# A change to a kernel

A Trainium2 kernel in Tile for eight cores. Each change is traced through the code before it is run; then its result is given, and at the end why.

## The inputs

From the reference program:

~~~python
kernel_name = 'mk_vit_tower_d1_tok_img1024_r4_e7ac50'
~~~

The reference program's inputs, by name, type and shape, before any split over the cores:

~~~text
x: bfloat16 [4, 1, 1024, 256]
L0_tok_W1: bfloat16 [256, 128]
L0_tok_b1: bfloat16 [128]
L0_tok_W2: bfloat16 [128, 1]
L0_tok_b2: bfloat16 [1]
L0_attn_ln1_g: bfloat16 [256]
L0_attn_ln1_b: bfloat16 [256]
L0_attn_ln2_g: bfloat16 [256]
L0_attn_ln2_b: bfloat16 [256]
L0_attn_att_mix_k: bfloat16 [1, 1, 256]
L0_attn_att_mix_v: bfloat16 [1, 1, 256]
L0_attn_att_mix_r: bfloat16 [1, 1, 256]
L0_attn_time_decay: bfloat16 [256]
L0_attn_time_first: bfloat16 [256]
L0_attn_Wk: bfloat16 [256, 256]
L0_attn_Wv: bfloat16 [256, 256]
L0_attn_Wr: bfloat16 [256, 256]
L0_attn_Wo: bfloat16 [256, 256]
L0_attn_ffn_mix_k: bfloat16 [1, 1, 256]
L0_attn_ffn_mix_r: bfloat16 [1, 1, 256]
L0_attn_Wk_ffn: bfloat16 [1024, 256]
L0_attn_Wr_ffn: bfloat16 [256, 256]
L0_attn_Wv_ffn: bfloat16 [256, 1024]
L0_ffn_Wg: bfloat16 [256, 1]
L0_ffn_Wq: bfloat16 [256, 256]
L0_ffn_Wk: bfloat16 [256, 256]
L0_ffn_Wv: bfloat16 [256, 256]
L0_ffn_Wo: bfloat16 [256, 256]
~~~

## The kernel

This version passes the check below.

~~~python
from contextlib import ExitStack
import numpy as np
import concourse.bass as bass
from concourse import mybir
from concourse.replica_groups import get_cc_xor_peer_info
F32 = mybir.dt.float32
F32R = mybir.dt.float32r
BF = mybir.dt.bfloat16
F16 = mybir.dt.float16
I32 = mybir.dt.int32
ALU = mybir.AluOpType
ACT = mybir.ActivationFunctionType
AX = mybir.AxisListType
ALL = [list(range(8))]
EPS = 1e-5
NEG = -1e38
TIE = 1e-30
def input_shard_spec():
    return {"x": (("core_a", "core_b"), None, None, None)}
def _core_consts():
    c = np.zeros((8, 128, 16), np.float32)
    for r in range(8):
        half = r & 1
        c[r, :, 0] = half
        c[r, :, 1] = 0.0 if half else NEG
        c[r, :, 2] = 0.0 if half else TIE
        c[r, :, 3] = TIE if half else 0.0
        if half:
            c[r, :, 4 + r - 1] = 1.0
        c[r, :, 12] = 256.0 * half
        c[r, :, 13] = -256.0 * half
        c[r, 16::32, 14] = 16.0
    return c
def kernel(tc, ins, outs):
    nc = tc.nc
    v, s, g, pe = nc.vector, nc.scalar, nc.gpsimd, nc.tensor
    x = ins["x"]
    out = outs[0].rearrange("b t c -> (b t) c")
    W = {k: a for k, a in ins.items()}
    tri = np.triu(np.ones((128, 128), np.float32), 1) * TIE
    ident = np.eye(128, dtype=np.float32)
    ramp = np.tile((511 - np.arange(512, dtype=np.float32))[None], (128, 1))
    iota = np.tile(np.arange(512, dtype=np.float32)[None], (128, 1))
    slotid = np.zeros((128, 4), np.float32)
    for st in range(4):
        slotid[:, st] = st * 128 + np.arange(128)
    sc_np = np.concatenate([ident, tri, ramp, iota, slotid], 1)
    sconst_d = nc.inline_tensor(sc_np, name="sconst")
    cconst_d = nc.inline_tensor(_core_consts(), name="cconst")
    pid = nc.sync.partition_id()
    half = pid & 1 if hasattr(pid, "__and__") else pid % 2
    with (
        tc.sbuf_pool(name="sb", bufs=1) as sb,
        tc.sbuf_pool(name="wk", bufs=2) as wk,
        ExitStack() as tc_stack,
    ):
        SHARE = {"z": "z", "z2": "z", "tok": "z", "xn": "xn", "xn2": "xn", "d1": "d", "d2": "d", "kr": "kr", "th2": "kr",
                 "ks": "ks", "base": "ks",
                 "C": "C", "big": "C", "vs": "vs", "lb": "vs", "th": "th", "Lr": "th", "X": "X", "PT": "X"}
        LATE = {"C", "big", "P", "kT", "qT", "selT", "rrow", "fin0", "fin1", "fin2", "fin3", "mqp", "mkp", "rcv16", "Vt"}
        for a_, b_ in (("xk", "xk2"), ("xr", "xr2")):
            for e_ in "hl":
                SHARE[a_ + e_] = SHARE[b_ + e_] = a_ + e_
        def T(shape, dt=F32, name=None):
            return (wb if name in LATE else sb).tile(shape, dt, name=name, tag=SHARE.get(name, name))
        def R(shape, dt, tag, bufs=2):
            return (wa if tag in SCAN else wk).tile(shape, dt, tag=tag, name=tag, bufs=bufs)
        SCAN = {"amin", "amax", "e2b", "e2", "AB", "D"}
        early = ExitStack()
        ps1 = ExitStack()
        pp_ = ps1.enter_context(tc.psum_pool(name="ps", bufs=8))
        wa = early.enter_context(tc.sbuf_pool(name="wa", bufs=1))
        def PS(shape=(128, 512), dt=F32):
            return pp_.tile(list(shape), dt, tag="ps", name="ps")
        xt = T([128, 4, 256], BF, "xt")
        nc.sync.dma_start(out=xt[:], in_=x[0, 0, bass.ds(half * 512, 512), :].rearrange("(t p) c -> p t c", p=128))
        xh = T([1, 256], BF, "xh")
        nc.sync.dma_start(out=xh[:], in_=x[0, 0, bass.ds(half * 511, 1), :])
        cc_ = T([128, 16], F32, "cc")
        nc.sync.dma_start(out=cc_[:], in_=cconst_d[bass.ds(pid, 1), :, :].rearrange("o p c -> (o p) c"))
        sc_ = T([128, 128 + 128 + 512 + 512 + 4], F32, "sc")
        nc.scalar.dma_start(out=sc_[:], in_=sconst_d[:, :])
        idf = sc_[:, 0:128]
        tri_ = sc_[:, 128:256]
        ramp_ = sc_[:, 256:768]
        iota_ = sc_[:, 768:1280]
        slotid_ = sc_[:, 1280:1284]
        vrow = T([22, 128], BF, "vrow")
        names = ["ln1_g", "ln1_b", "att_mix_k", "att_mix_v", "att_mix_r", "time_decay", "time_first",
                 "ln2_g", "ln2_b", "ffn_mix_k", "ffn_mix_r"]
        for i, n in enumerate(names):
            a = W["L0_attn_" + n]
            a = a[:] if len(a.shape) == 1 else a[0, 0, :]
            nc.scalar.dma_start(out=vrow[2 * i:2 * i + 2, :], in_=a.rearrange("(t p) -> t p", p=128))
        def load_w(name, rows, cols, eng):
            t = T([128, rows // 128, cols], BF, "w_" + name)
            eng.dma_start(out=t[:], in_=W[name].rearrange("(t p) c -> p t c", p=128))
            return t
        wk_n = load_w("L0_attn_Wk", 256, 256, nc.sync)
        wv_n = load_w("L0_attn_Wv", 256, 256, nc.sync)
        wr_n = load_w("L0_attn_Wr", 256, 256, nc.sync)
        wo_n = load_w("L0_attn_Wo", 256, 256, nc.sync)
        wkf_n = load_w("L0_attn_Wk_ffn", 1024, 256, nc.sync)
        wrf_n = load_w("L0_attn_Wr_ffn", 256, 256, nc.sync)
        wvf_n = load_w("L0_attn_Wv_ffn", 256, 1024, nc.sync)
        mq_n = load_w("L0_ffn_Wq", 256, 256, nc.sync)
        mk_n = load_w("L0_ffn_Wk", 256, 256, nc.sync)
        mv_n = load_w("L0_ffn_Wv", 256, 256, nc.sync)
        mo_n = load_w("L0_ffn_Wo", 256, 256, nc.sync)
        wg_row = T([1, 256], BF, "wg_row")
        nc.sync.dma_start(out=wg_row[:], in_=W["L0_ffn_Wg"].rearrange("c o -> o c"))
        half_m = cc_[:, 0:1]
        neg_m = cc_[:, 1:2]
        sel8 = cc_[:, 4:12]
        idb = T([128, 128], BF, "idb")
        v.tensor_copy(idb[:], idf)
        ones_b = T([128, 128], BF, "ones_b")
        g.memset(ones_b[:], 1.0)
        ones_f = T([128, 128], F32, "ones_f")
        g.memset(ones_f[:], 1.0)
        vp = PS((128, 22), BF)
        pe.transpose(vp[:], vrow[:], idb[0:22, 0:22])
        V = T([128, 22], F32, "V")
        v.tensor_copy(V[:], vp[:])
        def vec(n):
            i = names.index(n)
            return V[:, 2 * i:2 * i + 2]
        omm = T([128, 5, 2], F32, "omm")
        for i, n in enumerate(["att_mix_k", "att_mix_v", "att_mix_r", "ffn_mix_k", "ffn_mix_r"]):
            v.tensor_scalar(omm[:, i, :], vec(n), -1.0, 1.0, ALU.mult, ALU.add)
        negw = T([128, 2], F32, "negw")
        s.activation(negw[:], vec("time_decay"), ACT.Exp)
        w_ = T([128, 2], F32, "w_")
        v.tensor_scalar(w_[:], negw[:], -1.0, None, ALU.mult)
        u_ = vec("time_first")
        gm = T([128, 2], F32, "gm")
        v.tensor_scalar(gm[:], vec("ln1_g"), half_m, None, ALU.mult)
        bm = T([128, 2], F32, "bm")
        v.tensor_scalar(bm[:], vec("ln1_b"), half_m, None, ALU.mult)
        def transpose_w(nat, ot, it, name):
            t = T([128, it, ot * 128], BF, name)
            blocks = [(i, o) for i in range(it) for o in range(ot)]
            for b0 in range(0, len(blocks), 8):
                blk = blocks[b0:b0 + 8]
                p = PS((128, len(blk) * 128), BF)
                for k, (i, o) in enumerate(blk):
                    pe.transpose(p[:, k * 128:(k + 1) * 128], nat[:, o, i * 128:(i + 1) * 128], idb[:])
                flat = t[:].rearrange("p i o -> p (i o)")
                nc.any.tensor_copy(flat[:, b0 * 128:(b0 + len(blk)) * 128], p[:])
            return t
        wkT = transpose_w(wk_n, 2, 2, "wkT")
        wvT = transpose_w(wv_n, 2, 2, "wvT")
        wrT = transpose_w(wr_n, 2, 2, "wrT")
        def rsqrt(o, i):
            n = o.shape[-1]
            a = R([128, n], F32, f"rq_a{n}")
            y0 = R([128, n], I32, f"rq_i{n}")
            t1 = R([128, n], F32, f"rq_t{n}")
            v.tensor_scalar(a[:], i, EPS, None, ALU.add)
            v.tensor_scalar(y0[:], a[:].bitcast(I32), -0.5, 1597463007.0, ALU.mult, ALU.add)
            y = y0[:].bitcast(F32)
            for it in range(3):
                v.tensor_tensor(t1[:], y, y, ALU.mult)
                v.scalar_tensor_tensor(t1[:], t1[:], -0.5, a[:], ALU.mult, ALU.mult)
                v.scalar_tensor_tensor(o if it == 2 else y, t1[:], 1.5, y, ALU.add, ALU.mult)
        def stats(src, n, mv, st):
            for t in range(n):
                v.bn_stats(st[:, t, :], src(t))
                v.bn_aggr(mv[:, t, :], st[:, t, :])
        mv1 = T([128, 5, 2], F32, "mv1")
        g.memset(mv1[:], 1.0)
        st1 = T([128, 5, 6], F32, "st1")
        stats(lambda t: xt[:, t, :], 4, mv1, st1)
        v.bn_stats(st1[0:1, 4, :], xh[:])
        v.bn_aggr(mv1[0:1, 4, :], st1[0:1, 4, :])
        rs1 = T([128, 5], F32, "rs1")
        rsqrt(rs1[:], mv1[:, :, 1])
        t5 = T([128, 5], F32, "t5")
        v.tensor_tensor(t5[:], rs1[:], rs1[:], ALU.mult)
        v.tensor_tensor(t5[:], t5[:], mv1[:, :, 1], ALU.mult)
        rz = T([128, 5], F32, "rz")
        rsqrt(rz[:], t5[:])
        v.tensor_tensor(rz[:], rz[:], rs1[:], ALU.mult)
        z = T([128, 4, 256], F32, "z")
        for t in range(4):
            v.tensor_scalar(z[:, t, :], xt[:, t, :], mv1[:, t, 0:1], rz[:, t:t + 1], ALU.subtract, ALU.mult)
        zh = T([1, 256], F32, "zh")
        v.tensor_scalar(zh[:], xh[:], mv1[0:1, 4, 0:1], rz[0:1, 4:5], ALU.subtract, ALU.mult)
        X = T([128, 4, 256], F32, "X")
        for t in range(4):
            g.tensor_scalar(X[:, t, :], xt[:, t, :], mv1[:, t, 0:1], rs1[:, t:t + 1], ALU.subtract, ALU.mult)
        def to_channels(src, dst, gv, bv):
            for ct in range(2):
                p = PS()
                for t in range(4):
                    pe.transpose(p[:, t * 128:(t + 1) * 128], src[:, t, ct * 128:(ct + 1) * 128], idf)
                s.activation(dst[:, ct, 1:513], p[:], ACT.Identity, bias=bv[:, ct:ct + 1], scale=gv[:, ct:ct + 1])
        xn = T([128, 2, 513], F32, "xn")
        to_channels(z, xn, vec("ln1_g"), vec("ln1_b"))
        for ct in range(2):
            p = PS((128, 1))
            pe.transpose(p[:], zh[:, ct * 128:(ct + 1) * 128], idf[0:1, 0:1])
            s.activation(xn[:, ct, 0:1], p[:], ACT.Identity, bias=bm[:, ct:ct + 1], scale=gm[:, ct:ct + 1])
        def diff(xn_, name):
            d = T([128, 2, 512], F32, name)
            for ct in range(2):
                g.tensor_tensor(d[:, ct, :], xn_[:, ct, 0:512], xn_[:, ct, 1:513], ALU.subtract)
            return d
        def mix(xn_, d, i, name):
            hi = T([128, 2, 512], BF, name + "h")
            lo = T([128, 2, 512], BF, name + "l")
            for ct in range(2):
                xm = R([128, 512], F32, "xm", 4)
                v.scalar_tensor_tensor(xm[:], d[:, ct, :], omm[:, i, ct:ct + 1], xn_[:, ct, 1:513], ALU.mult, ALU.add)
                s.copy(hi[:, ct, :], xm[:])
                g.tensor_tensor(lo[:, ct, :], xm[:], hi[:, ct, :], ALU.subtract)
            return hi, lo
        def proj(hl, wT, m):
            p = PS()
            n = 0
            for ct in range(2):
                for a in hl:
                    pe.matmul(p[:], lhsT=wT[:, ct, m * 128:(m + 1) * 128], rhs=a[:, ct, :], start=n == 0, stop=n == 3)
                    n += 1
            return p
        d1 = diff(xn, "d1")
        xk = mix(xn, d1, 0, "xk")
        xv = mix(xn, d1, 1, "xv")
        xr = mix(xn, d1, 2, "xr")
        kp = [proj(xk, wkT, m) for m in range(2)]
        ks = T([128, 2, 512], F32, "ks")
        for ct in range(2):
            s.copy(ks[:, ct, :], kp[ct][:])
        pend = T([128, 2], F32, "pend")
        kr = T([128, 2, 512], F32, "kr")
        for ct in range(2):
            v.scalar_tensor_tensor(kr[:, ct, :], ramp_, w_[:, ct:ct + 1], ks[:, ct, :], ALU.mult, ALU.add)
            v.reduce_max(pend[:, ct:ct + 1], kr[:, ct, :], axis=AX.X)
        pall = T([128, 8, 2], F32, "pall")
        with tc.collective(replica_groups=ALL, shared_outs=[pall[:]], sems=1) as cc:
            inc = cc.remote_dma_broadcast_einops(pall[:], pend[:], remote_sem=cc.sems[0], repeat="R p f -> S p R f")
            cc.wait_inc(cc.sems[0], inc, acquire=[pall[:]])
        vs = T([128, 2, 512], F32, "vs")
        for ct in range(2):
            p = proj(xv, wvT, ct)
            s.copy(vs[:, ct, :], p[:])
        npend = T([128, 2], F32, "npend")
        v.tensor_scalar(npend[:], pend[:], -1.0, None, ALU.mult)
        ab = T([128, 2, 2], F32, "ab")
        for ct in range(2):
            ek = R([128, 512], F32, "ek")
            s.activation(ek[:], kr[:, ct, :], ACT.Exp, bias=npend[:, ct:ct + 1], accum_out=ab[:, 1, ct:ct + 1])
            ek2 = R([128, 512], F32, "ek2")
            v.scalar_tensor_tensor(ek2[:], ek[:], 1.0, vs[:, ct, :], ALU.mult, ALU.mult, accum_out=ab[:, 0, ct:ct + 1])
        aball = T([128, 8, 4], F32, "aball")
        with tc.collective(replica_groups=ALL, shared_outs=[aball[:]], sems=1) as cc:
            inc = cc.remote_dma_broadcast_einops(aball[:], ab[:].rearrange("p a b -> p (a b)"), remote_sem=cc.sems[0], repeat="R p f -> S p R f")
            cc.wait_inc(cc.sems[0], inc, acquire=[aball[:]])
        th = T([128, 2, 512], F32, "th")
        for ct in range(2):
            p = proj(xr, wrT, ct)
            s.activation(th[:, ct, :], p[:], ACT.Tanh, scale=0.5)
        def select_prev(allt, n, name):
            tmp = T([128, n, 8], F32, name + "t")
            v.tensor_tensor(tmp[:], allt[:].rearrange("p r c -> p c r"), sel8.unsqueeze(1).to_broadcast([128, n, 8]), ALU.mult)
            o = T([128, n], F32, name)
            v.reduce_sum(o[:], tmp[:], axis=AX.X)
            return o
        p0 = select_prev(pall, 2, "p0")
        PPt = T([128, 2, 513], F32, "PPt")
        v.tensor_scalar(PPt[:, :, 0], p0[:], neg_m, None, ALU.add)
        ab0 = select_prev(aball, 4, "ab0")
        rwh = T([128, 2, 512], BF, "rwh")
        rwl = T([128, 2, 512], BF, "rwl")
        for ct in range(2):
            v.tensor_tensor_scan(PPt[:, ct, 1:513], w_[:, ct:ct + 1].to_broadcast([128, 512]), ks[:, ct, :],
                                 PPt[:, ct, 0:1], ALU.add, ALU.max)
            D = R([128, 512], F32, "D")
            v.tensor_tensor(D[:], ks[:, ct, :], PPt[:, ct, 0:512], ALU.subtract)
            amin = R([128, 2, 512], F32, "amin")
            amax = R([128, 2, 512], F32, "amax")
            v.tensor_scalar(amin[:, 0, :], D[:], negw[:, ct:ct + 1], 0.0, ALU.add, ALU.min)
            v.tensor_scalar(amax[:, 0, :], D[:], negw[:, ct:ct + 1], 0.0, ALU.add, ALU.max)
            v.tensor_scalar(amin[:, 1, :], D[:], u_[:, ct:ct + 1], 0.0, ALU.add, ALU.min)
            v.tensor_scalar(amax[:, 1, :], D[:], u_[:, ct:ct + 1], 0.0, ALU.add, ALU.max)
            e1 = amax
            s.activation(e1[:], amax[:], ACT.Exp, scale=-1.0)
            e2b = R([128, 2, 512], F32, "e2b")
            s.activation(e2b[:, 1, :], amin[:, 0, :], ACT.Exp)
            e2 = R([128, 2, 512], F32, "e2")
            s.activation(e2[:, 1, :], amin[:, 1, :], ACT.Exp)
            g.tensor_tensor(e2b[:, 0, :], e2b[:, 1, :], vs[:, ct, :], ALU.mult)
            g.tensor_tensor(e2[:, 0, :], e2[:, 1, :], vs[:, ct, :], ALU.mult)
            AB = R([128, 2, 513], F32, "AB")
            for a in (1, 0):
                v.tensor_copy(AB[:, a, 0:1], ab0[:, 2 * a + ct:2 * a + ct + 1])
                v.tensor_tensor_scan(AB[:, a, 1:513], e1[:, 0, :], e2b[:, a, :], ab0[:, 2 * a + ct:2 * a + ct + 1],
                                     ALU.mult, ALU.add)
            nd = amin
            v.tensor_tensor(nd[:], AB[:, :, 0:512], e1[:, 1, :].unsqueeze(1).to_broadcast([128, 2, 512]), ALU.mult)
            v.tensor_tensor(nd[:], nd[:], e2[:], ALU.add)
            q = R([128, 512], F32, "ek")
            v.reciprocal(q[:], nd[:, 1, :])
            v.tensor_tensor(q[:], q[:], nd[:, 0, :], ALU.mult)
            rw = R([128, 512], F32, "ek2")
            v.scalar_tensor_tensor(rw[:], th[:, ct, :], 1.0, q[:], ALU.add, ALU.mult)
            s.copy(rwh[:, ct, :], rw[:])
            v.tensor_tensor(rwl[:, ct, :], rw[:], rwh[:, ct, :], ALU.subtract)
        early.close()
        wb = tc_stack.enter_context(tc.sbuf_pool(name="wb", bufs=1, reuse_waits="tile"))
        woT = transpose_w(wo_n, 2, 2, "woT")
        wkfT = transpose_w(wkf_n, 8, 2, "wkfT")
        wrfT = transpose_w(wrf_n, 2, 2, "wrfT")
        wvfT = transpose_w(wvf_n, 2, 8, "wvfT")
        x1 = T([128, 4, 256], F32, "x1")
        mv2 = T([128, 4, 2], F32, "mv2")
        st2 = T([128, 4, 6], F32, "st2")
        z2 = T([128, 4, 256], F32, "z2")
        rs2 = T([128, 4], F32, "rs2")
        def tok_proj(hl, wT, t):
            p = PS((128, 256))
            n = 0
            for ct in range(2):
                for a in hl:
                    pe.matmul(p[:], lhsT=a[:, ct, t * 128:(t + 1) * 128], rhs=wT[:, ct, :], start=n == 0, stop=n == 3)
                    n += 1
            return p
        def ln_tile(src, t, mv, st, rs, dst):
            v.bn_stats(st[:, t, :], src[:, t, :])
            v.bn_aggr(mv[:, t, :], st[:, t, :])
            rsqrt(rs[:, t:t + 1], mv[:, t, 1:2])
            v.tensor_scalar(dst[:, t, :], src[:, t, :], mv[:, t, 0:1], rs[:, t:t + 1], ALU.subtract, ALU.mult)
        for t in range(4):
            p = tok_proj((rwh, rwl), woT, t)
            v.scalar_tensor_tensor(x1[:, t, :], p[:], 0.5, X[:, t, :], ALU.mult, ALU.add)
            ln_tile(x1, t, mv2, st2, rs2, z2)
        xn2 = T([128, 2, 513], F32, "xn2")
        to_channels(z2, xn2, vec("ln2_g"), vec("ln2_b"))
        lastc = T([128, 2], F32, "lastc")
        v.tensor_copy(lastc[:], xn2[:, :, 512])
        lall = T([128, 8, 2], F32, "lall")
        with tc.collective(replica_groups=ALL, shared_outs=[lall[:]], sems=1) as cc:
            inc = cc.remote_dma_broadcast_einops(lall[:], lastc[:], remote_sem=cc.sems[0], repeat="R p f -> S p R f")
            cc.wait_inc(cc.sems[0], inc, acquire=[lall[:]])
        l0 = select_prev(lall, 2, "l0")
        v.tensor_copy(xn2[:, :, 0], l0[:])
        base = T([128, 4, 256], F32, "base")
        for t in range(4):
            g.tensor_tensor(base[:, t, :], x1[:, t, :], xt[:, t, :], ALU.add)
        d2 = diff(xn2, "d2")
        xk2 = mix(xn2, d2, 3, "xk2")
        xr2 = mix(xn2, d2, 4, "xr2")
        kfh = T([128, 8, 512], BF, "kfh")
        kfl = T([128, 8, 512], BF, "kfl")
        for f in range(8):
            p = proj(xk2, wkfT, f)
            r = R([128, 512], F32, "ek")
            s.activation(r[:], p[:], ACT.Relu)
            kf = R([128, 512], F32, "ek2")
            v.tensor_tensor(kf[:], r[:], r[:], ALU.mult)
            s.copy(kfh[:, f, :], kf[:])
            v.tensor_tensor(kfl[:, f, :], kf[:], kfh[:, f, :], ALU.subtract)
        th2 = T([128, 4, 256], F32, "th2")
        for t in range(4):
            p = tok_proj(xr2, wrfT, t)
            s.activation(th2[:, t, :], p[:], ACT.Tanh, scale=0.5)
        h2 = T([128, 4, 256], F32, "h2")
        mv3 = T([128, 4, 2], F32, "mv3")
        st3 = T([128, 4, 6], F32, "st3")
        rs3 = T([128, 4], F32, "rs3")
        tok = T([128, 4, 256], F32, "tok")
        tok16 = T([128, 8, 256], F16, "tok16")
        lg = T([128, 8], F32, "lg")
        wgb = T([128, 256], F32, "wgb")
        pw = PS((128, 256))
        pe.matmul(pw[:], lhsT=ones_b[0:1, :], rhs=wg_row[:], start=True, stop=True)
        s.copy(wgb[:], pw[:])
        for t in range(4):
            p = PS((128, 256))
            n = 0
            for f in range(8):
                for a in (kfh, kfl):
                    pe.matmul(p[:], lhsT=a[:, f, t * 128:(t + 1) * 128], rhs=wvfT[:, f, :], start=n == 0, stop=n == 15)
                    n += 1
            sk = R([128, 256], F32, "sk")
            v.scalar_tensor_tensor(sk[:], th2[:, t, :], 1.0, p[:], ALU.add, ALU.mult)
            v.scalar_tensor_tensor(h2[:, t, :], sk[:], 0.5, base[:, t, :], ALU.mult, ALU.add)
            ln_tile(h2, t, mv3, st3, rs3, tok)
            s.copy(tok16[:, t, :], tok[:, t, :])
            tw = R([128, 256], F32, "tw")
            v.scalar_tensor_tensor(tw[:], tok[:, t, :], 1.0, wgb[:], ALU.mult, ALU.mult, accum_out=lg[:, t:t + 1])
        snd16 = T([128, 4, 256], F16, "rcv16")
        rlg = T([128, 4], F32, "rlg")
        lgo = T([128, 4], F32, "lgo")
        v.tensor_copy(lgo[:], lg[:, 0:4])
        def pair_exchange(items, stream):
            with tc.collective(replica_groups=ALL, shared_outs=[d for d, _ in items], sems=len(items), stream=stream,
                               alternate_barrier_sems=True) as cc:
                for arm in tc.SwitchCoreId([mybir.EngineType.Pool], n=128):
                    peer = get_cc_xor_peer_info(arm.logical, 1, node_id_4=arm.node_id_4)
                    for i, (d, a) in enumerate(items):
                        cc.remote_dma(d, a, remote_sem=cc.sems[i], pid=peer.peer_pid, routing_id=peer.peer_routing_id,
                                      dma_engine_mask=peer.peer_dma_mask)
                for i, (d, a) in enumerate(items):
                    cc.wait_inc(cc.sems[i], 16, acquire=[d])
        pair_exchange([(rlg[:], lgo[:]), (snd16[:], tok16[:, 0:4, :])], "pair")
        v.tensor_copy(lg[:, 4:8], rlg[:])
        def tk(t):
            return tok16[:, t, :] if t < 4 else snd16[:, t - 4, :]
        lb = T([128, 8, 128], F32, "lb")
        for hf in range(2):
            v.tensor_copy(lb[:, 4 * hf:4 * hf + 4, :], lg[:, 4 * hf:4 * hf + 4].unsqueeze(2).to_broadcast([128, 4, 128]))
        Lr = T([128, 1024], F32, "Lr")
        for hf in range(2):
            p = PS()
            for t in range(4):
                pe.transpose(p[:, t * 128:(t + 1) * 128], lb[:, 4 * hf + t, :], idf)
            s.copy(Lr[:, hf * 512:(hf + 1) * 512], p[:])
        C = T([128, 8, 1024], BF, "C")
        for j in range(8):
            hf, jt = j // 4, j % 4
            lj = lg[:, j:j + 1]
            oth = slice(512, 1024) if hf == 0 else slice(0, 512)
            v.tensor_scalar(C[:, j, oth], Lr[:, oth], lj, cc_[:, 2 + hf:3 + hf], ALU.subtract, ALU.is_lt)
            b = hf * 512
            if jt > 0:
                v.tensor_scalar(C[:, j, b:b + jt * 128], Lr[:, b:b + jt * 128], lj, 0.0, ALU.subtract, ALU.is_lt)
            if jt < 3:
                v.tensor_scalar(C[:, j, b + jt * 128 + 128:b + 512], Lr[:, b + jt * 128 + 128:b + 512], lj, TIE,
                                ALU.subtract, ALU.is_lt)
            dsl = slice(b + jt * 128, b + jt * 128 + 128)
            v.scalar_tensor_tensor(C[:, j, dsl], Lr[:, dsl], lj, tri_, ALU.subtract, ALU.is_lt)
        rkp = PS((128, 8))
        for i in range(8):
            for j in range(8):
                pe.matmul(rkp[:, i:i + 1], lhsT=C[:, j, i * 128:(i + 1) * 128], rhs=ones_b[:, 0:1], start=j == 0, stop=j == 7)
        rk = T([128, 8], F32, "rk")
        v.tensor_copy(rk[:], rkp[:])
        rrp = PS()
        for j in range(8):
            pe.matmul(rrp[:], lhsT=ones_b[:], rhs=C[:, j, 0:512], start=j == 0, stop=j == 7)
        rrow = T([128, 512], F32, "rrow")
        s.copy(rrow[:], rrp[:])
        io16 = T([128, 512], F16, "io16")
        v.tensor_scalar(io16[:, 0:256], iota_[:, 0:256], cc_[:, 12:13], None, ALU.add)
        v.tensor_scalar(io16[:, 256:512], iota_[:, 256:512], cc_[:, 13:14], None, ALU.add)
        slid = T([128, 4], F32, "slid")
        v.tensor_scalar(slid[:, 0:2], slotid_[:, 0:2], cc_[:, 12:13], None, ALU.add)
        v.tensor_scalar(slid[:, 2:4], slotid_[:, 2:4], cc_[:, 13:14], None, ALU.add)
        P = T([128, 8, 512], F16, "P")
        for t in range(8):
            v.tensor_scalar(P[:, t, :], io16[:], rk[:, t:t + 1], None, ALU.is_equal)
        PT = T([128, 4, 512], BF, "PT")
        for st in range(4):
            v.tensor_scalar(PT[:, st, :], rrow[:], slid[:, st:st + 1], None, ALU.is_equal)
        selT = T([128, 2, 512], F16, "selT")
        for ct in range(2):
            p = PS()
            for t in range(8):
                pe.matmul(p[:], lhsT=tk(t)[:, ct * 128:(ct + 1) * 128], rhs=P[:, t, :], start=t == 0, stop=t == 7)
            s.copy(selT[:, ct, :], p[:])
        lgx = T([128, 8, 2], BF, "lgx")
        v.tensor_copy(lgx[:, :, 0], lg[:])
        v.tensor_tensor(lgx[:, :, 1], lg[:], lgx[:, :, 0], ALU.subtract)
        gp = PS((128, 2, 2))
        for qt in range(2):
            for t in range(8):
                pe.matmul(gp[:, qt, :], lhsT=P[:, t, qt * 128:(qt + 1) * 128], rhs=lgx[:, t, :], start=t == 0, stop=t == 7)
        gl = T([128, 2, 2], F32, "gl")
        v.tensor_copy(gl[:], gp[:])
        gate = T([128, 2], F32, "gate")
        v.tensor_tensor(gate[:], gl[:, :, 0], gl[:, :, 1], ALU.add)
        s.activation(gate[:], gate[:], ACT.Tanh, scale=0.5)
        v.tensor_scalar(gate[:], gate[:], 0.5, 0.5, ALU.mult, ALU.add)
        ps1.close()
        pa = tc_stack.enter_context(tc.psum_pool(name="pa", bufs=1))
        def PA(shape, tag, bufs, dt=F32):
            return pa.tile(list(shape), dt, tag=tag, name=tag, bufs=bufs)
        def pad_heads(nat, name):
            t = T([128, 2, 16, 32], BF, name)
            g.memset(t[:], 0.0)
            for ct in range(2):
                g.tensor_copy(t[:, ct, :, 0:16], nat[:, ct, :].rearrange("p (h d) -> p h d", d=16))
            return t
        mqp = pad_heads(mq_n, "mqp")
        mkp = pad_heads(mk_n, "mkp")
        qT = T([128, 4, 256], F16, "qT")
        kT = T([128, 4, 512], F16, "kT")
        Vt = T([128, 4, 16, 17], BF, "Vt")
        g.memset(Vt[:, :, :, 16:17], 1.0)
        mz = [T([128, 4, 32], BF, f"mz{i}") for i in range(3)]
        for m in mz:
            g.memset(m[:], 0.0)
        negi = T([128, 128], BF, "negi")
        v.tensor_scalar(negi[:], idf, -1.0 / 16, None, ALU.mult)
        for gi in range(4):
            p = PA((128, 256), "s", 3)
            for ct in range(2):
                pe.matmul(p[:], lhsT=mqp[:, ct, 4 * gi:4 * gi + 4, :].rearrange("p h d -> p (h d)"), rhs=selT[:, ct, 0:256],
                          start=ct == 0, stop=ct == 1)
            v.tensor_scalar(qT[:, gi, :], p[:], 0.25, None, ALU.mult)
            p = PA((128, 512), "st", 4)
            for ct in range(2):
                pe.matmul(p[:], lhsT=mkp[:, ct, 4 * gi:4 * gi + 4, :].rearrange("p h d -> p (h d)"), rhs=selT[:, ct, :],
                          start=ct == 0, stop=ct == 1)
            s.activation(kT[:, gi, :], p[:], ACT.Identity, bias=cc_[:, 14:15])
        for st in range(4):
            p = PA((128, 256), "st", 4)
            for ct in range(2):
                pe.matmul(p[:], lhsT=selT[:, ct, st * 128:(st + 1) * 128], rhs=mv_n[:, ct, :], start=ct == 0, stop=ct == 1)
            s.copy(Vt[:, st, :, 0:16], p[:].rearrange("p (h d) -> p h d", d=16))
        ogs = [T([128, 256], BF, f"og{i}") for i in range(4)]
        fin = [T([128, 256], BF, f"fin{t}") for t in range(4)]
        bigt = T([128, 4, 8, 256], BF, "big")
        big = [bigt[:, t, :, :] for t in range(4)]
        fp = []
        def fin_first():
            for k in range(2):
                fp.append(PA((128, 2, 256), "s", 3))
            for t in range(4):
                for st in (0, 2):
                    pe.matmul(fp[t // 2][:, t % 2, :], lhsT=PT[:, st, t * 128:(t + 1) * 128], rhs=ogs[st][:], start=st == 0 and t % 2 == 0,
                              stop=False, skip_group_check=True)
        UNITS = [(qt, gi, j) for qt in range(2) for gi in range(4) for j in range(4)]
        ops_ = PA((128, 512), "ops", 1)
        sps = {}
        qas = {}
        def s_mm(u):
            qt, gi, j = UNITS[u]
            hp = slice(32 * j, 32 * j + 32)
            sps[u] = PA((128, 512), "s", 3)
            pe.matmul(sps[u][:], lhsT=qT[hp, gi, qt * 128:qt * 128 + 128], rhs=kT[hp, gi, :], start=True, stop=True)
        def s_max(u):
            v.reduce_max(mz[(u // 4) % 3][:, UNITS[u][2], 16:17], sps.pop(u)[:], axis=AX.X)
        def aug_mm(i):
            p = ops_[:, 384:512]
            pe.matmul(p, lhsT=mz[i % 3][:].rearrange("p a b -> p (a b)"), rhs=negi[:], start=True, stop=True,
                      skip_group_check=True)
            return p
        def aug_add(i, p):
            qt, gi, _ = UNITS[4 * i]
            qas[i] = R([128, 128], F16, "qa", 3)
            v.tensor_tensor(qas[i][:], p, qT[:, gi, qt * 128:qt * 128 + 128], ALU.add)
        def st_mm(us):
            tiles = [PA((128, 4, 128), "st", 4) for _ in us]
            for kt in range(4):
                for t, u in zip(tiles, us):
                    qt, gi, j = UNITS[u]
                    hp = slice(32 * j, 32 * j + 32)
                    pe.matmul(t[:, kt, :], lhsT=kT[hp, gi, kt * 128:(kt + 1) * 128], rhs=qas[u // 4][hp, :], start=True, stop=True)
            r = []
            for t, u in zip(tiles, us):
                pT = R([128, 4, 128], BF, "pT", 5)
                s.activation(pT[:], t[:], ACT.Exp)
                r.append((u, pT))
            return r
        def pv(items):
            for u, pT in items:
                qt, gi, j = UNITS[u]
                h = 4 * gi + j
                for kt in range(4):
                    pe.matmul(ops_[:, 17 * h:17 * h + 17], lhsT=pT[:, kt, :], rhs=Vt[:, kt, h, :], start=kt == 0, stop=kt == 3,
                              skip_group_check=True)
                if h == 15:
                    post(qt)
        def post(qt):
            ops = ops_[:, 0:272].rearrange("p (h d) -> p h d", d=17)
            rec = R([128, 16], F32, "rec")
            v.reciprocal(rec[:], ops[:, :, 16])
            on = R([128, 16, 16], BF, "on")
            v.tensor_tensor(on[:], ops[:, :, 0:16], rec[:].unsqueeze(2).to_broadcast([128, 16, 16]), ALU.mult)
            onf = on[:].rearrange("p h d -> p (h d)")
            oTp = PA((128, 2, 128), "st", 4, BF)
            for ct in range(2):
                pe.transpose(oTp[:, ct, :], onf[:, ct * 128:(ct + 1) * 128], idb[:])
            oT = R([128, 2, 128], BF, "oT")
            v.tensor_copy(oT[:], oTp[:])
            p = PA((128, 256), "st", 4)
            for ct in range(2):
                pe.matmul(p[:], lhsT=oT[:, ct, :], rhs=mo_n[:, ct, :], start=ct == 0, stop=ct == 1)
            v.tensor_scalar(ogs[qt][:], p[:], gate[:, qt:qt + 1], None, ALU.mult)
            pair_exchange([(ogs[2 + qt][:], ogs[qt][:])], "pair")
        s_mm(0)
        s_mm(1)
        prev = []
        for m in range(20):
            i = m // 2 - 1
            pa_ = aug_mm(i) if m % 2 == 0 and 0 <= i < 8 else None
            if 2 * m + 2 < 32:
                s_mm(2 * m + 2)
            if 2 * m < 32:
                s_max(2 * m)
            if pa_ is not None:
                aug_add(i, pa_)
            cur = st_mm((2 * m - 6, 2 * m - 5)) if 0 <= 2 * m - 6 < 32 else []
            if 2 * m + 3 < 32:
                s_mm(2 * m + 3)
            if 2 * m + 1 < 32:
                s_max(2 * m + 1)
            pv(prev)
            prev = cur
            if m == 17:
                fin_first()
        pv(prev)
        for t in range(4):
            for st in (1, 3):
                pe.matmul(fp[t // 2][:, t % 2, :], lhsT=PT[:, st, t * 128:(t + 1) * 128], rhs=ogs[st][:], start=False, stop=st == 3,
                          skip_group_check=True)
            v.tensor_tensor(fin[t][:], fp[t // 2][:, t % 2, :], h2[:, t, :], ALU.add)
        with tc.collective(replica_groups=ALL, shared_outs=[bigt[:]], sems=4) as cc:
            incs = [cc.remote_dma_broadcast_einops(big[t], fin[t][:], remote_sem=cc.sems[t], repeat="R p f -> S p R f")
                    for t in range(4)]
            for t in range(4):
                cc.wait_inc(cc.sems[t], incs[t], acquire=[big[t]])
        for t in range(4):
            for i, eng in enumerate((nc.sync, nc.scalar)):
                eng.dma_start(out=out[i * 2048:(i + 1) * 2048, :].rearrange("(r t p) c -> t p r c", p=128, t=4)[t],
                              in_=big[t][:, 4 * i:4 * i + 4, :])
~~~

## The check

Each version is built for the chip and then run in the instruction-level simulator with its race detector on. The run must end, and the outputs must be finite and agree with the reference within bounds. A version can fail by a data race, a semaphore race, a deadlock, NaN or inf, wrong values, a read of memory that it has not written, or a refusal by the build. The simulator fills memory that was never written with NaN and refuses most reads of bytes that still belong to an earlier tile. Tile gives a tile its slot at its first write; tiles of one tag take their slots in the order in which the code first writes them, while other ready work may be reordered; a deadlock over slots is found when the kernel is built.

## Change 1, to the kernel above

~~~diff
--- before.py
+++ after.py
@@ -607,11 +607,19 @@
                 pe.matmul(fp[t // 2][:, t % 2, :], lhsT=PT[:, st, t * 128:(t + 1) * 128], rhs=ogs[st][:], start=False, stop=st == 3,
                           skip_group_check=True)
             v.tensor_tensor(fin[t][:], fp[t // 2][:, t % 2, :], h2[:, t, :], ALU.add)
-        with tc.collective(replica_groups=ALL, shared_outs=[bigt[:]], sems=4) as cc:
-            incs = [cc.remote_dma_broadcast_einops(big[t], fin[t][:], remote_sem=cc.sems[t], repeat="R p f -> S p R f")
-                    for t in range(4)]
+        with tc.collective(replica_groups=ALL, shared_outs=[bigt[:]], sems=4, stream="r0", alternate_barrier_sems=True) as cc:
+            for arm in tc.SwitchCoreId([mybir.EngineType.Pool], n=128):
+                r = arm.logical % 8
+                peer = get_cc_xor_peer_info(arm.logical, r, node_id_4=arm.node_id_4)
+                for t in range(4):
+                    cc.remote_dma(big[t][:, r, :], fin[t][:], remote_sem=cc.sems[t], pid=peer.peer_pid,
+                                  routing_id=peer.peer_routing_id, dma_engine_mask=peer.peer_dma_mask)
             for t in range(4):
-                cc.wait_inc(cc.sems[t], incs[t], acquire=[big[t]])
+                for arm in tc.SwitchCoreId([mybir.EngineType.Pool], n=128):
+                    if arm.logical % 8 == 0:
+                        n = sum(bin(get_cc_xor_peer_info(arm.logical ^ r, r, node_id_4=arm.node_id_4).peer_dma_mask).count("1")
+                                for r in range(8))
+                        cc.wait_inc(cc.sems[t], n, acquire=[big[t]])
         for t in range(4):
             for i, eng in enumerate((nc.sync, nc.scalar)):
                 eng.dma_start(out=out[i * 2048:(i + 1) * 2048, :].rearrange("(r t p) c -> t p r c", p=128, t=4)[t],
~~~

### Trace

1. The diff has one hunk, in the final exchange.
   - The collective line gains `stream="r0", alternate_barrier_sems=True`. It keeps `shared_outs=[bigt[:]]` and `sems=4`.
   - Four `remote_dma_broadcast_einops` calls become `cc.remote_dma(big[t][:, r, :], fin[t][:], ...)` inside a 128-arm `SwitchCoreId` on Pool.
   - The unconditional `cc.wait_inc(cc.sems[t], incs[t], acquire=[big[t]])` moves inside arms guarded by `if arm.logical % 8 == 0`, with a computed count `n`.
   - The output loop is unchanged. It reads `big[t][:, 4 * i:4 * i + 4, :]` through the sync and scalar queues.
   - Buffers touched: `bigt` ([128, 4, 8, 256] BF, pool `wb`, tag "C") and `fin[0..3]`. No tile is added and no PSUM is touched.

2. Shapes and legality of the new operands. `big[t]` is `bigt[:, t, :, :]`, shape [128, 8, 256]. With r in 0..7, `big[t][:, r, :]` is [128, 256] BF, and `fin[t][:]` is [128, 256] BF. Shapes and dtypes match, so no cast is involved. Both sides are SBUF, and the source is a tile written by `v.tensor_tensor(fin[t][:], fp[t // 2][:, t % 2, :], h2[:, t, :], ALU.add)`. The source is written before the send, and Tile carries that dependency. Nothing is wrong in the operand form.

3. Who receives? The lines are `r = arm.logical % 8` and `peer = get_cc_xor_peer_info(arm.logical, r, ...)`. `pair_exchange` calls the same helper with 1 as second argument to reach the other core of the pair, so that argument is the xor distance. The count line also pairs `arm.logical ^ r` with `r`, which fits this reading.
   - Logical 0: r = 0, peer 0 ^ 0 = 0. It sends to itself, into row 0.
   - Logical 1: r = 1, peer 1 ^ 1 = 0. It sends to core 0, into row 1.
   - Logical 4: r = 4, peer 4 ^ 4 = 0, row 4.
   - Logical 7: r = 7, peer 7 ^ 7 = 0, row 7.
   In every arm the peer is logical minus r, the first core of the group of eight. There is no loop over distances 0..7 on the send side. Each core issues four transfers, one per t, all to core 0.

4. Is core 0 complete? Rows 0..7 of `big[t]` come from cores 0..7, one each, for t = 0..3. That is 32 blocks of 256 BF, which cover all 8192 elements per partition. The row order agrees with the removed `repeat="R p f -> S p R f"`, where R is the sender. The eight writes to one t go to disjoint rows, so they do not collide. Core 0's data set is complete.

5. Does core 0's wait count match? For logical 0 the sum runs over r = 0..7 and counts the mask bits of `get_cc_xor_peer_info(0 ^ r, r)`, which are the same calls the senders make. In the passing pair exchange one transfer is waited for with 16. The sum is right if each transfer raises the semaphore by the number of mask bits, for example 8 × 16 = 128 if every mask has 16 bits. The contents of the masks, and what a transfer adds when its mask has fewer than 16 bits, are left out. The Trainium skill's DMA Bandwidth & Descriptors page states 16 as the full completion increment of an ordinary DMA, and does not say what a mask does to a remote one. This point stays open.

6. Which wait belongs to cores 1..7? The guard is `if arm.logical % 8 == 0`. For arms 1..7, 9..15 and so on the body is empty, so those cores execute no wait on `cc.sems[t]`. By step 3 no transfer raises those semaphores on cores 1..7 either. They therefore cannot hang on this wait: the missing wait and the missing increments agree. Core 0 has its eight senders, and no sender waits for core 0's receipt in the printed lines. No cycle shows.

7. What do cores 1..7 read afterwards? The output loop stands outside any `SwitchCoreId`, so every core runs all eight `dma_start` calls. On core 3, t = 0, i = 0, the source is `big[0][:, 0:4, :]`. The question is who wrote those bytes, under that name, on core 3. The candidates are:
   - a remote write: step 3 sends nothing to core 3, not even its own row, because logical 3 writes row 3 on core 0;
   - a local write: `big` appears only at its allocation, in the collective and in the output loop, and no memset or copy fills it.
   So on core 3 none of the 32 blocks is written. The same holds on cores 1, 2, 4, 5, 6 and 7.

8. What do the bytes hold then? `SHARE` maps both "C" and "big" to tag "C", and both names are in `LATE`, so they share the single slot of `wb` (bufs=1). `C` is [128, 8, 1024] BF: 8 × 1024 × 2 = 16384 bytes per partition. `bigt` is 4 × 8 × 256 × 2 = 16384 bytes. The C loop fills each j over 1024 columns: the other half, the parts before and after the diagonal, and the diagonal block. For j = 0 these are 512..1023, 128..511 and 0..127. Thus the slot on cores 1..7 still contains the comparison matrix of the earlier tile, over exactly the range that `big` covers. The first output DMA there reads bytes belonging to an earlier tile, which the simulator refuses.

9. Could `shared_outs=[bigt[:]]` or `acquire=[big[t]]` supply the data? They name the destination for ordering and slot assignment and move no bytes. The acquire on cores 1..7 also lies in arms that do not run. At build time the collective can count as the writer of `bigt`, so the build need not object, while at run time seven cores have no write. If the read were allowed, the 0/1 entries of `C` would reach the output of those cores, which would be wrong values.

10. Remaining places. The traced program contains 16 `wait_inc` calls per semaphore, one per arm 0, 8, ..., 120, of which a core runs at most one. Whether the builder accepts repeated acquires, or an xor distance of 0, is not printed. The `fin` tiles are not rewritten after the send, so there is no later overwrite of a source in flight.

11. Weighing. The certain fault on every schedule is that cores 1..7 read `big` with no write behind it, in a slot whose last contents are `C`. The possible faults, a builder refusal of the guarded waits or a count that disagrees with the masks, rest on unseen lines. The forecast is a refused read of another tile's data at the output DMAs of the seven non-root cores, with wrong values as the next likeliest form.

Verdict before the run: it reads memory that it has not written, or goes out of bounds (chance of passing: 8 in 100).

### Result

The version read memory that it had not written, or went out of bounds.

~~~text
concourse.bass_interp.WorkerFailure: Worker process crashed during simulation: 2 (exit code 1), 3 (exit code 1), 4 (exit code 1), 7 (exit code 1), 8 (exit code 1)
Worker 2 raised RuntimeError: Attempt to read data for sbuf tensor big_1481 (id: 215) accessed memory that's potentially conflicting with
- C_1227 (line 65, id: 187)
(The other workers' errors are in this exception's `raised`, and on stderr.)
~~~

## Trying a fix

Steps 3, 7 and 8 found it: worker 2's `big_1481` is read where `C_1227` still lies, because each arm sends only to the group's first core. A repair must push every core's rows to all eight distances; this one also declares the count on every arm.

~~~diff
--- before.py
+++ after.py
@@ -610,15 +610,15 @@
         with tc.collective(replica_groups=ALL, shared_outs=[bigt[:]], sems=4, stream="r0", alternate_barrier_sems=True) as cc:
             for arm in tc.SwitchCoreId([mybir.EngineType.Pool], n=128):
-                r = arm.logical % 8
-                peer = get_cc_xor_peer_info(arm.logical, r, node_id_4=arm.node_id_4)
+                me = arm.logical % 8
+                peers = [get_cc_xor_peer_info(arm.logical, r, node_id_4=arm.node_id_4) for r in range(8)]
                 for t in range(4):
-                    cc.remote_dma(big[t][:, r, :], fin[t][:], remote_sem=cc.sems[t], pid=peer.peer_pid,
-                                  routing_id=peer.peer_routing_id, dma_engine_mask=peer.peer_dma_mask)
+                    for peer in peers:
+                        cc.remote_dma(big[t][:, me, :], fin[t][:], remote_sem=cc.sems[t], pid=peer.peer_pid,
+                                      routing_id=peer.peer_routing_id, dma_engine_mask=peer.peer_dma_mask)
             for t in range(4):
                 for arm in tc.SwitchCoreId([mybir.EngineType.Pool], n=128):
-                    if arm.logical % 8 == 0:
-                        n = sum(bin(get_cc_xor_peer_info(arm.logical ^ r, r, node_id_4=arm.node_id_4).peer_dma_mask).count("1")
-                                for r in range(8))
-                        cc.wait_inc(cc.sems[t], n, acquire=[big[t]])
+                    n = sum(bin(get_cc_xor_peer_info(arm.logical ^ r, r, node_id_4=arm.node_id_4).peer_dma_mask).count("1")
+                            for r in range(8))
+                    cc.wait_inc(cc.sems[t], n, acquire=[big[t]])
         for t in range(4):
             for i, eng in enumerate((nc.sync, nc.scalar)):
~~~

Every core now receives eight disjoint rows per `t`, row by sender, and its output DMAs wait for them, so no byte of `C` is read. The new risks are the mask-based count, which likely equals what a transfer adds but rests on unseen lines, the self transfer at distance 0, and eight times as many sends per arm. A wrong count would show as a hang or a race, so a pass is likely but not certain. Chance of passing: 66 in 100.

The patched version passed the check.

The patch cures the fault: every core is sent all eight rows and waits for them. The pass, not on a chip, bears out the mask-based count and distance 0 in the simulator, which the try guessed at; the new sends and the new declarations were not tested apart. It gives up the gather to one core. "A repair must push every core's rows to all eight distances" is too strong: a gather followed by a broadcast could also fill every core.

## Why change 1 failed

The deciding rule is the check's refusal of a read of bytes that still belong to an earlier tile. "C" and "big" share one slot, and on cores 1 to 7 nothing takes it over with data. Before the change the broadcast wrote all eight rows on every core, and each acquire held the output DMAs for them.

On a chip (not run), cores 1 to 7 would store finite 0/1 entries of `C` in `out` and core 0 its full data.

The trace in hindsight. The forecast was right. Steps 3, 7 and 8 decided it and hold.

Step 6 is false in "execute no wait on `cc.sems[t]`" as a difference between cores: `wait_inc` only declares a count and by default executes nothing on any core. Its "the missing wait and the missing increments agree" is not the reason either: the reads after the join wait for the largest count on every core, and the join pads the arms that announced nothing up to it. So cores 1 to 7 do not hang, and their reads go ahead without data. Step 10's "a core runs at most one" holds only as a count of arms entered. Step 9's "also lies in arms that do not run" misleads in the same way: an acquire declared in one arm binds the reads after the join on every core, for the padded count, though it brings no data.

Step 8's 16384 bytes, step 7's eight DMAs and step 10's 16 arms recount correctly. Step 9's "which would be wrong values" was not tested, since the read was refused first.

Step 5's mask count and step 10's doubts about repeated acquires and distance 0 rested on unseen lines. The patched version keeps the count and distance 0, declares the count in every arm, and passes, so none of these is a fault in the check.

To carry over. When a broadcast is replaced by point-to-point sends, list for every core who writes each destination row, and compare that with every read that still runs on all cores after the join; a wait declared only in some arms proves no data on the others.
